# A change to a kernel

A Trainium2 kernel in raw Bass. Each change is traced through the code before it is run; then its result is given, and at the end why.

## The inputs

From the reference program:

~~~python
kernel_name = 'mk_flamingo_gated_d1_seqx_r2_9a48d0'
~~~

The reference program's inputs, by name, type and shape:

~~~text
x: float32 [16, 224, 512]
ctx_1024: float32 [16, 750, 512]
g_xattn: float32 [1]
g_ffn: float32 [1]
L0_ffn_gate_w: float32 [512, 8]
L0_ffn_w1: float32 [8, 512, 256]
L0_ffn_w2: float32 [8, 256, 512]
L0_ffn_w3: float32 [8, 512, 256]
~~~

## The kernel

This version passes the check below. Parts that the changes do not touch are left out, as marked.

~~~python
import concourse.bass as bass
from concourse import mybir
from contextlib import ExitStack
import numpy as np
F32 = mybir.dt.float32
F16 = mybir.dt.float16
I32 = mybir.dt.int32
U32 = mybir.dt.uint32
ALU = mybir.AluOpType
ACT = mybir.ActivationFunctionType
AX = mybir.AxisListType
B, S, D = 16, 224, 512
C = 750
E, HID, TOPK = 8, 256, 2
T = B * S
EPS = 1e-5
X_BITS = 10
TOP = 15
BIAS, MANT = 127, 23
HID_BITS = TOP - 2 * ((D - 1).bit_length() + TOP)
PARTS = ((0, 0), (0, 1), (1, 0))
A_BITS = -(D - 1).bit_length()
E_MIN = BIAS - 127 + TOP
P = 128
TT = S // 2
CR, NC = 125, 6
NQ = NC // 2
CS = CR + 1
KD = D // P
KH = HID // P
EB = T // P
TRASH = E * EB
NB = (T * TOPK) // P + E - 1
PEEL = 3
AHEAD = 2
NBM = NB + AHEAD
RING = 6
assert (NB - AHEAD - 1) % RING == 0
def hold(eng, sem, value):
    eng.wait_ge(sem, value)
    eng.nop(nofuse=True)
def later(i, n):
    return not isinstance(i, int) or i >= n
class Seq:
    def __init__(self, eng, sem, base=0):
        self.eng, self.sem, self.base, self.n = eng, sem, base, 0
    def done(self, ins):
        self.n += 1
        return ins.then_inc(self.sem, 1)
    def hold(self):
        hold(self.eng, self.sem, self.base + self.n)
    def settle(self):
        self.eng.wait_ge(self.sem, self.base + self.n)
def build(nc, x, ctx, g_xattn, g_ffn, gate_w, w1, w2, w3, out):
    xf_dram = nc.dram_tensor("xf_rows", (T + P, D), F32).ap()
    table = nc.dram_tensor("route_table", ((TRASH + 1) * P, 2), I32).ap()
    st = ExitStack()
    with st:
        def sb(name, shape, dt=F32):
            return st.enter_context(nc.sbuf_tensor(name, shape, dt))
        def ps(name, shape, dt=F32):
            return st.enter_context(nc.psum_tensor(name, shape, dt))
        def sem(name):
            return st.enter_context(nc.semaphore(name))
        w13 = sb("w13", [P, E * KD * 2 * 2 * HID], F16)
        w2s = sb("w2s", [P, E * KH * 2 * D], F16)
        w_raw = sb("w_raw", [P, KD * HID])
        w_max = sb("w_max", [P, 1])
        w_gmax = sb("w_gmax", [P, 1])
        w_exp = sb("w_exp", [P, 1], I32)
        w_expf = sb("w_expf", [P, 1])
        w_s = sb("w_s", [P, 1], I32)
        w_inv = sb("w_inv", [P, 3, E], I32)
        w1_s = sb("w1_s", [P, E])
        q_tmp = sb("q_tmp", [P, 2, E])
        Q = sb("Q", [P, E * 3])
# ... lines 77 to 84 left out
        tok = sb("tok", [TT, 2])
# ... lines 86 to 89 left out
        ctx_raw = sb("ctx_raw", [P, NC, D])
        ctx_part = [[sb(f"ctx_part{u}{h}", [CR, NC, D], F16) for h in range(2)] for u in range(2)]
        ctxT_buf = [sb(f"ctxT{u}", [P, 2 * KD * NC * CS], F16) for u in range(2)]
        ctxT = [b[:, :].rearrange("p (g c) -> p g c", g=2 * KD) for b in ctxT_buf]
        ctx_max = sb("ctx_max", [P, 1])
        ctx_gmax = sb("ctx_gmax", [P, 1])
        ctx_exp = sb("ctx_exp", [P, 1], I32)
        ctx_expf = sb("ctx_expf", [P, 1])
        ctx_s = [sb(f"ctx_s{u}", [P, 1], I32) for u in range(2)]
        ctx_inv = sb("ctx_inv", [P, 1], I32)
# ... lines 100 to 111 left out
        mv1 = sb("mv1", [TT, 2, 2])
# ... lines 113 to 120 left out
        M = sb("M", [TT, 2, E])
        R = sb("R", [TT, 2, E])
        dl = sb("dl", [TT, 2, E])
        ex = sb("ex", [TT, 2, E])
        sm = sb("sm", [TT, 2])
        rs = sb("rs", [TT, 2])
        pos_e = sb("pos_e", [TT, 2, E])
        pos_o = sb("pos_o", [TT, 2, TOPK, E])
        pos_f = sb("pos_f", [TT, 2 * TOPK])
        pos_i = [sb(f"pos_i{u}", [TT, 2 * TOPK], I32) for u in range(2)]
        route = [sb(f"route{u}", [TT, 2, TOPK, 2], I32) for u in range(2)]
# ... lines 132 to 151 left out
        bank = [ps(f"bank{n}", [P, 512]) for n in range(8)]
# ... lines 153 to 158 left out
        pool_seq = sem("pool_seq")
        dve_seq = sem("dve_seq")
        tanh_ready = sem("tanh_ready")
        table_ready = sem("table_ready")
        x_loaded = [sem(f"x_loaded{u}") for u in range(2)]
        ctx_loaded = [sem(f"ctx_loaded{q}") for q in range(NQ)]
        ctx_max_ready, ctx_gmax_ready, ctx_scaled = (sem(n) for n in ("ctx_max_ready", "ctx_gmax_ready", "ctx_scaled"))
        ctx_high, ctx_split = sem("ctx_high"), sem("ctx_split")
        a_high, a_split, xn_high = sem("a_high"), sem("a_split"), sem("xn_high")
        w_loaded, w_max_ready, w_gmax_ready, w_scaled = (sem(n) for n in ("w_loaded", "w_max_ready", "w_gmax_ready", "w_scaled"))
        w_high, w_split, q_ready, cols_ready = (sem(n) for n in ("w_high", "w_split", "q_ready", "cols_ready"))
        ctxT_made, ctxT_ready = sem("ctxT_made"), sem("ctxT_ready")
        h_made, a_ready, attn_part = sem("h_made"), sem("a_ready"), sem("attn_part")
# ... lines 172 to 174 left out
        mv1_ready, mv2_ready, rstd1_ready, rstd2_ready = (sem(n) for n in ("mv1_ready", "mv2_ready", "rstd1_ready", "rstd2_ready"))
        logits_made, mask_ready, rank_made, pos_read = (sem(n) for n in ("logits_made", "mask_ready", "rank_made", "pos_read"))
        dl_ready, ex_ready = sem("dl_ready"), sem("ex_ready")
        route_ready = sem("route_ready")
# ... lines 179 to 190 left out
        added = sem("added")
        def batches(eng, body, seq=None, steps=0):
            for i in range(PEEL):
                body(i, i % 2, i // 2)
            pairs = (B - 1 - PEEL) // 2
            with eng.Fori(0, pairs) as it:
                if seq:
                    total, seq.base, seq.n = seq.base + seq.n, it * steps + (seq.base + seq.n), 0
                body(it * 2 + PEEL, PEEL % 2, it + PEEL // 2)
                body(it * 2 + (PEEL + 1), (PEEL + 1) % 2, it + (PEEL + 1) // 2)
                if seq:
                    assert seq.n == steps, seq.n
            if seq:
                seq.base, seq.n = total + pairs * steps, 0
            body(B - 1, (B - 1) % 2, (B - 1) // 2)
        def weight_at(kind, e, part):
            if kind == 2:
                return w2s[:, bass.ds(e * (KH * 2 * D), KH * 2 * D)].rearrange("p (k h n) -> p k h n", k=KH, h=2)[:, :, part, :]
            return w13[:, bass.ds(e * (KD * 4 * HID), KD * 4 * HID)].rearrange("p (k h n) -> p k h n", k=KD, h=2)[:, :, part, kind * HID:(kind + 1) * HID]
        def first_matrix(body, i, u, h):
            if not later(i, 1):
                body(0, 2, E - 1)
            elif u:
                body(h * 3 + 1, 0, h)
            else:
                body(h * 3, 2, h - 1)
        def second_matrix(body, i, u, h):
            if u:
                body(h * 3 + 2, 1, h)
# ... lines 220 to 228 left out
            def load_x(i, u):
                sp.dma_start(x_sb[u][:, :, :], x[bass.ds(i * S, S), :].rearrange("(t p) d -> p t d", p=TT)).then_inc(x_loaded[u], 16)
            def load_ctx(i, q):
                sp.dma_start(ctx_raw[0:CR, 2 * q:2 * q + 2, :],
                             ctx[bass.ds(i * C + 2 * q * CR, 2 * CR), :].rearrange("(c p) d -> p c d", p=CR)).then_inc(ctx_loaded[q], 16)
# ... lines 234 to 253 left out
            def store_rows(j):
                sp.wait_ge(x2_ready, j * 2 + 2)
                sp.dma_start(out[bass.ds(j * S, S), :].rearrange("(t p) d -> p t d", p=TT), x2[:, :, :]).then_inc(x2_stored, 16)
            def store_norm(j):
                sp.wait_ge(xf_ready, j * 2 + 2)
                sp.dma_start(xf_dram[bass.ds(j * S, S), :].rearrange("(t p) d -> p t d", p=TT), xf[:, :, :]).then_inc(xf_stored, 16)
            def step(i, u, h, load_two=True):
                last = isinstance(i, int) and i == B - 1
                if later(i, 1):
                    store_rows(i - 1)
                    if not last:
                        load_x(i + 1, 1 - u)
                    store_norm(i - 1)
                if load_two:
                    for q in range(NQ - 1):
                        sp.wait_ge(ctx_split, i * NQ + (NQ + q + 1))
                        load_ctx(i + 2, q)
                second_matrix(load_weight, i, u, h)
                if load_two:
                    sp.wait_ge(ctx_split, i * NQ + 2 * NQ)
                    load_ctx(i + 2, NQ - 1)
                if not last:
                    first_matrix(load_weight, i + 1, 1 - u, h + u)
# ... lines 277 to 305 left out
        def _(pool):
# ... lines 307 to 319 left out
            seq.done(g.iota(init_i, pattern=[[1, TRASH + 1]], base=0, channel_multiplier=TRASH + 1))
            seq.done(g.memset(init_t[:, :, :], 0))
            seq.hold()
            seq.done(g.memset(ctx_max[:, :], 0.0))
            seq.done(g.affine_select(out=ident[:, :], in_=ident[:, :], compare_op=ALU.not_equal, fill=1.0, base=0, pattern=[[-1, P]], channel_multiplier=1))
            seq.done(g.affine_select(out=lower[:, :], in_=lower[:, :], compare_op=ALU.is_gt, fill=0.0, base=0, pattern=[[1, TT]], channel_multiplier=-1))
            seq.hold()
            seq.done(g.tensor_copy(ident16[:, :], ident[:, :]))
            def inv_std(mv, at, ready, out_ready, n):
                hold(pool, ready, n)
                seq.done(g.tensor_scalar(ve[:, at:at + 2], mv[:, :, 1], EPS, None, ALU.add))
                seq.hold()
                g.tensor_tensor(rstd[:, at:at + 2], ve[:, at:at + 2], neg_half[:, at:at + 2], ALU.pow).then_inc(out_ready, 1)
            def max_over_partitions(dst, src, ready, out_ready, n):
                hold(pool, ready, n)
                g.partition_all_reduce(dst, src, P, bass.bass_isa.ReduceOp.max).then_inc(out_ready, 1)
            def weight_max(n, kind, e):
                max_over_partitions(w_gmax[:, :], w_max[:, :], w_max_ready, w_gmax_ready, n + 1)
            def exps(j):
                hold(pool, dl_ready, j + 1)
                g.tensor_tensor(ex[:, :, :].rearrange("p t e -> p (t e)"), euler[:, :], dl[:, :, :].rearrange("p t e -> p (t e)"), ALU.pow).then_inc(ex_ready, 1)
            def send_routes(j, v):
                hold(pool, route_ready, j + 1)
                for t in range(2):
                    for k in range(TOPK):
                        m = t * TOPK + k
                        g.indirect_dma_start(out=table, out_offset=bass.IndirectOffsetOnAxis(ap=pos_i[v][:, m:m + 1], axis=0),
                                             in_=route[v][:, t, k, :], in_offset=None).then_inc(routed[v], 16)
            max_over_partitions(ctx_gmax[:, :], ctx_max[:, :], ctx_max_ready, ctx_gmax_ready, 1)
            inv_std(mv1, 0, mv1_ready, rstd1_ready, 1)
            pool.wait_ge(table_ready, 48)
            def step(i, u, h):
                last = isinstance(i, int) and i == B - 1
                if later(i, 1):
                    inv_std(mv2, 2, mv2_ready, rstd2_ready, i)
                if later(i, 2):
                    send_routes(i - 2, u)
                first_matrix(weight_max, i, u, h)
                if not last:
                    max_over_partitions(ctx_gmax[:, :], ctx_max[:, :], ctx_max_ready, ctx_gmax_ready, i + 2)
                    inv_std(mv1, 0, mv1_ready, rstd1_ready, i + 2)
                second_matrix(weight_max, i, u, h)
                if later(i, 1):
                    exps(i - 1)
            batches(pool, step, seq, 4)
            inv_std(mv2, 2, mv2_ready, rstd2_ready, B)
            send_routes(B - 2, (B - 2) % 2)
            exps(B - 1)
            send_routes(B - 1, (B - 1) % 2)
            pool.wait_ge(phase2, 1)
            for v in range(2):
                pool.wait_ge(routed[v], 16 * 2 * TOPK * B // 2)
            def gather(b, n, lap):
                hold(pool, meta_loaded[n], lap * 16 + 16)
                g.indirect_dma_start(out=xg[n % 2], out_offset=None, in_=xf_dram,
                                     in_offset=bass.IndirectOffsetOnAxis(ap=meta[n][:, 0:1], axis=0)).then_inc(gathered[n % 2], 16)
            def scatter(b, n):
                pool.wait_ge(y_ready, b + 1)
                if not (isinstance(b, int) and b == 0):
                    hold(pool, added, b * 16)
                g.indirect_dma_start(out=out, out_offset=bass.IndirectOffsetOnAxis(ap=meta[n][:, 0:1], axis=0),
                                     in_=y_sb[n % 2], in_offset=None, compute_op=ALU.add).then_inc(added, 16)
            for b in range(AHEAD):
                gather(b, b, 0)
# ... lines 384 to 394 left out
        def _(act):
            a = nc.scalar
            act.wait_ge(small_loaded, 48)
            a.activation(g_tanh[:, :], g_raw[:, :], ACT.Tanh).then_inc(tanh_ready, 1)
            def ctx_high_part(i, u, q):
                if q == 0:
                    hold(act, ctx_scaled, i + 1)
                    if later(i, 2):
                        act.wait_ge(attn_part, i * NQ - NQ)
                c = slice(2 * q, 2 * q + 2)
                a.activation(ctx_part[u][0][:, c, :], ctx_raw[0:CR, c, :], ACT.Copy, scale=ctx_s[u][0:CR, :].bitcast(F32)).then_inc(ctx_high, 1)
            def ctxT_out(i, u, c):
                act.wait_ge(ctxT_made, i * NC + c + 1)
                a.activation(ctxT[u][:, :, c * CS:c * CS + CR], T_half[c % 2], ACT.Copy).then_inc(ctxT_ready, 1)
            def gelu(i, u, q):
                n, m = i * NQ + q, (u + q) % 2
                act.wait_ge(h_made, n + 1)
                if later(i, 1) or q == 2:
                    act.wait_ge(a_split, n - 1)
                a.activation(a_f[m][:, :], H_ps[m][0:CR, 0:2 * S], ACT.Gelu_apprx_tanh, scale=h_s[u][0:CR, :]).then_inc(a_ready, 1)
                act.wait_ge(a_ready, n + 1)
                if later(i, 1):
                    act.wait_ge(attn_part, n + 1 - NQ)
                a.activation(a_part[0][:, 2 * q:2 * q + 2, :].rearrange("p c s -> p (c s)"), a_f[m][:, :], ACT.Copy, scale=a_s[u][0:CR, :]).then_inc(a_high, 1)
            def xfT_out(idx, t):
                act.wait_ge(small_made, idx + 1)
                a.activation(xfT[:, t, :, :], X_ps[:, 0:KD * TT].rearrange("p (k r) -> p k r", k=KD), ACT.Copy).then_inc(small_ready, 1)
            def xnT_high(idx, u, t):
                act.wait_ge(small_made, idx + 1)
                a.activation(xnT[u][:, 0, :, t * TT:(t + 1) * TT], X_ps[:, 0:KD * TT].rearrange("p (k r) -> p k r", k=KD), ACT.Copy, scale=2.0 ** X_BITS).then_inc(xn_high, 1)
            def weight_high(n, kind, e):
                hold(act, w_scaled, n + 1)
                a.activation(weight_at(kind, e, 0), w_raw[:, :].rearrange("p (k n) -> p k n", k=(KD, KD, KH)[kind]), ACT.Copy, scale=w_s[:, :].bitcast(F32)).then_inc(w_high, 1)
            for q in range(NQ):
                ctx_high_part(0, 0, q)
            for c in range(NC):
                ctxT_out(0, 0, c)
            for t in range(2):
                xnT_high(t, 0, t)
            act.wait_ge(table_ready, 48)
            def step(i, u, h):
                last = isinstance(i, int) and i == B - 1
                gelu(i, u, 0)
                gelu(i, u, 1)
                if later(i, 1):
                    xfT_out(i * 4, 0)
                gelu(i, u, 2)
                if later(i, 1):
                    xfT_out(i * 4 + 1, 1)
                if not last:
                    ctx_high_part(i + 1, 1 - u, 0)
                    ctx_high_part(i + 1, 1 - u, 1)
                first_matrix(weight_high, i, u, h)
                if not last:
                    for c in range(2):
                        ctxT_out(i + 1, 1 - u, c)
                    ctx_high_part(i + 1, 1 - u, 2)
                    for t in range(2):
                        xnT_high(i * 4 + 2 + t, 1 - u, t)
                    for c in range(2, NC):
                        ctxT_out(i + 1, 1 - u, c)
                second_matrix(weight_high, i, u, h)
            batches(act, step)
            for t in range(2):
                xfT_out((B - 1) * 4 + 2 + t, t)
            def rows_high(b, u):
                act.wait_ge(xgT_made, b + 1)
                a.activation(xgT[u][0], T_ps[u][:, :], ACT.Copy, scale=2.0 ** X_BITS).then_inc(xgT_high, 1)
            def hid_high(b):
                act.wait_ge(hhT_made, b + 1)
                a.activation(hhT[0], bank[6][:, 0:KH * P], ACT.Copy).then_inc(hhT_high, 1)
            rows_high(0, 0)
            def y_out(b, u):
                act.wait_ge(y_made, b + 1)
                if not (isinstance(b, int) and b < 2):
                    act.wait_ge(added, (b - 1) * 16)
                a.activation(y_sb[u], O_ps[u][:, :], ACT.Copy, scale=cols[u][:, 1:2]).then_inc(y_ready, 1)
            def step2(b, n, lap):
# ... lines 473 to 475 left out
                rows_high(b + 1, 1 - u)
                act.wait_ge(cols_ready, b + 1)
                act.wait_ge(up_made, b + 1)
                if not first_:
                    act.wait_ge(hh_ready, b)
# ... lines 481 to 487 left out
        def _(dve):
            v = nc.vector
            seq = Seq(dve, dve_seq)
            dve.wait_ge(pool_seq, POOL_START)
            seq.done(v.tensor_scalar(init_i, init_i, P - 1, None, ALU.bitwise_and))
            seq.settle()
            v.tensor_scalar(init_t[:, :, 0], init_i, float(T), None, ALU.add).then_inc(consts, 1)
            def norm_stats(src, mv, ready):
                for t in range(2):
                    seq.done(v.bn_stats(stats[:, t, :], src[:, t, :]))
                seq.hold()
                for t in range(2):
                    last = v.bn_aggr(mv[:, t, :], stats[:, t, :])
                    if t == 0:
                        seq.done(last)
                last.then_inc(ready, 1)
            def scale_from(gmax, exp, expf, inv, s):
                seq.done(v.tensor_scalar(exp, gmax.bitcast(I32), MANT, None, ALU.logical_shift_right))
                seq.settle()
                seq.done(v.tensor_scalar(expf, exp, float(E_MIN), float(1 << MANT), ALU.max, ALU.mult))
                seq.settle()
                seq.done(v.tensor_scalar(inv, expf, float((TOP - 1) << MANT), None, ALU.subtract))
                return v.tensor_scalar(s, expf, -1.0, float((2 * BIAS + TOP - 1) << MANT), ALU.mult, ALU.add)
            def context_max(i):
                for q in range(NQ):
                    dve.wait_ge(ctx_loaded[q], i * 16 + 16)
                v.tensor_reduce(ctx_max[0:CR, :], ctx_raw[0:CR, :, :], AX.XY, ALU.max, apply_absolute_value=True).then_inc(ctx_max_ready, 1)
            def context_scale(i, u):
                dve.wait_ge(ctx_gmax_ready, i + 1)
                seq.done(scale_from(ctx_gmax[:, :], ctx_exp[:, :], ctx_expf[:, :], ctx_inv[:, :], ctx_s[u][:, :]))
                seq.settle()
                inv = ctx_inv[:, :].bitcast(F32)
                seq.done(v.tensor_scalar(a_s[u][:, :], ctx_s[u][:, :].bitcast(F32), 2.0 ** A_BITS, None, ALU.mult))
                seq.done(v.tensor_scalar(o_s[u][:, :], inv, inv, g_tanh[:, 0:1], ALU.mult, ALU.mult))
                seq.settle()
                seq.done(v.tensor_scalar(o_s[u][:, :], o_s[u][:, :], 2.0 ** -A_BITS, None, ALU.mult))
                seq.settle()
                v.tensor_scalar(h_s[u][:, :], inv, 2.0 ** -X_BITS, None, ALU.mult).then_inc(ctx_scaled, 1)
            def context_low(i, u, q):
                dve.wait_ge(ctx_high, i * NQ + q + 1)
                c = slice(2 * q, 2 * q + 2)
                v.scalar_tensor_tensor(ctx_part[u][1][:, c, :], ctx_raw[0:CR, c, :], ctx_s[u][0:CR, :].bitcast(F32), ctx_part[u][0][:, c, :],
                                       ALU.mult, ALU.subtract).then_inc(ctx_split, 1)
            def a_low(i, u, q):
                m = (u + q) % 2
                dve.wait_ge(a_high, i * NQ + q + 1)
                c = slice(2 * q, 2 * q + 2)
                high, low = (a_part[h][:, c, :].rearrange("p c s -> p (c s)") for h in range(2))
                v.scalar_tensor_tensor(low, a_f[m][:, :], a_s[u][0:CR, :], high, ALU.mult, ALU.subtract).then_inc(a_split, 1)
            def stats1(i, u, n_x):
                dve.wait_ge(x_loaded[u], n_x)
                norm_stats(x_sb[u], mv1, mv1_ready)
            def norm1(i, u):
                dve.wait_ge(mv1_ready, i + 1)
                dve.wait_ge(rstd1_ready, i + 1)
                if later(i, 1):
                    dve.wait_ge(small_made, i * 4 - 4 if later(i, 2) else 2)
                for t in range(2):
                    v.tensor_scalar(xn[:, t, :], x_sb[u][:, t, :], mv1[:, t, 0:1], rstd[:, t:t + 1], ALU.subtract, ALU.mult).then_inc(xn_ready, 1)
            def xnT_low(i, idx, u, t):
                dve.wait_ge(xn_high, i * 2 + t + 1)
                src = X_ps[:, 0:KD * TT].rearrange("p (k r) -> p k r", k=KD)
                high, low = (xnT[u][:, h, :, t * TT:(t + 1) * TT] for h in range(2))
                v.scalar_tensor_tensor(low, src, 2.0 ** X_BITS, high, ALU.mult, ALU.subtract).then_inc(small_ready, 1)
            def residual(j, u):
                dve.wait_ge(attn_part, j * NQ + NQ)
                if later(j, 1):
                    dve.wait_ge(x2_stored, j * 16)
                for t in range(2):
                    v.scalar_tensor_tensor(x2[:, t, :], O_ps[t][0:TT, :], o_s[u][0:TT, :], x_sb[u][:, t, :], ALU.mult, ALU.add).then_inc(x2_ready, 1)
                dve.wait_ge(x2_ready, j * 2 + 2)
                norm_stats(x2, mv2, mv2_ready)
            def norm2(j):
                dve.wait_ge(mv2_ready, j + 1)
                dve.wait_ge(rstd2_ready, j + 1)
                if later(j, 1):
                    dve.wait_ge(xf_stored, j * 16)
                    dve.wait_ge(small_made, j * 4 + 2)
                for t in range(2):
                    v.tensor_scalar(xf[:, t, :], x2[:, t, :], mv2[:, t, 0:1], rstd[:, 2 + t:3 + t], ALU.subtract, ALU.mult).then_inc(xf_ready, 1)
            def route_top(j):
                dve.wait_ge(logits_made, j + 1)
                seq.done(v.tensor_copy(lg[:, :, :].rearrange("p t e -> p (t e)"), lg_ps))
                seq.hold()
                for t in range(2):
                    seq.done(v.max(mx[:, t, :], lg[:, t, :]))
                seq.hold()
                for t in range(2):
                    seq.done(v.max_index(ix[:, t, :], mx[:, t, :], lg[:, t, :]))
                for t in range(2):
                    ins = v.tensor_scalar(dl[:, t, :], mx[:, t, :], mx[:, t, 0:1], None, ALU.subtract)
                    if t == 0:
                        seq.done(ins)
                ins.then_inc(dl_ready, 1)
                seq.settle()
                seq.done(v.tensor_copy(ixf[:, :, :], ix[:, :, 0:TOPK]))
                seq.settle()
                for t in range(2):
                    for k in range(TOPK):
                        seq.done(v.tensor_scalar(oh[:, t, k, :], iota_e[:, :], ixf[:, t, k:k + 1], None, ALU.is_equal))
                seq.settle()
                seq.done(v.tensor_tensor(M[:, :, :], oh[:, :, 0, :], oh[:, :, 1, :], ALU.add))
                seq.settle()
                v.tensor_tensor(R[:, 1, :], R[:, 0, :], M[:, 0, :], ALU.add).then_inc(mask_ready, 1)
            def route_scores(j, u, hj):
                dve.wait_ge(ex_ready, j + 1)
                seq.done(v.reduce_sum(sm[:, :], ex[:, :, :], AX.X))
                seq.settle()
                seq.done(v.reciprocal(rs[:, :], sm[:, :]))
                if later(j, 2):
                    dve.wait_ge(routed[u], hj * (16 * 2 * TOPK))
                for k in range(TOPK):
                    seq.done(v.tensor_copy(route[u][:, :, k, 0], tok[:, :]))
                seq.settle()
                for t in range(2):
                    seq.done(v.tensor_scalar(route[u][:, t, :, 1].bitcast(F32), ex[:, t, 0:TOPK], rs[:, t:t + 1], None, ALU.mult))
                seq.done(v.tensor_scalar(tok[:, :], tok[:, :], float(S), None, ALU.add))
            def route_pos(j, u):
                dve.wait_ge(rank_made, j + 1)
                seq.done(v.tensor_tensor(R[:, 0, :], R[:, 1, :], M[:, 1, :], ALU.add))
                for t in range(2):
                    ins = v.tensor_tensor(pos_e[:, t, :], rk_ps[:, t * E:(t + 1) * E], ebase[:, :], ALU.add)
                    if t == 0:
                        seq.done(ins)
                ins.then_inc(pos_read, 1)
                dve.wait_ge(pos_read, j + 1)
                seq.settle()
                for k in range(TOPK):
                    seq.done(v.tensor_tensor(pos_o[:, :, k, :], pos_e[:, :, :], oh[:, :, k, :], ALU.mult))
                seq.settle()
                seq.done(v.reduce_sum(pos_f[:, :], pos_o[:, :, :, :].rearrange("p t k e -> p (t k) e"), AX.X))
                seq.settle()
                v.tensor_copy(pos_i[u][:, :], pos_f[:, :]).then_inc(route_ready, 1)
            def weight_max(n, kind, e):
                dve.wait_ge(w_loaded, n * 16 + 16)
                v.tensor_reduce(w_max[:, :], w_raw[:, :], AX.X, ALU.max, apply_absolute_value=True).then_inc(w_max_ready, 1)
            def weight_scale(n, kind, e):
                dve.wait_ge(w_gmax_ready, n + 1)
                scale_from(w_gmax[:, :], w_exp[:, :], w_expf[:, :], w_inv[:, kind, bass.ds(e, 1)], w_s[:, :]).then_inc(w_scaled, 1)
                if kind == 0:
                    dve.wait_ge(w_scaled, n + 1)
                    seq.done(v.tensor_copy(w1_s[:, bass.ds(e, 1)], w_s[:, :].bitcast(F32)))
            def weight_low(n, kind, e):
                dve.wait_ge(w_high, n + 1)
                part = [weight_at(kind, e, h) for h in range(2)]
                v.scalar_tensor_tensor(part[1], w_raw[:, :].rearrange("p (k n) -> p k n", k=(KD, KD, KH)[kind]), w_s[:, :].bitcast(F32), part[0],
                                       ALU.mult, ALU.subtract).then_inc(w_split, 1)
            dve.wait_ge(tanh_ready, 1)
            context_max(0)
            stats1(0, 0, 16)
            context_scale(0, 0)
            context_low(0, 0, 0)
# ... lines 640 to 644 left out
            def step(i, u, h):
                last = isinstance(i, int) and i == B - 1
                j, w = i - 1, 1 - u
                if later(i, 1):
                    residual(j, w)
                a_low(i, u, 0)
                if later(i, 1):
                    norm2(j)
                if later(i, 2):
                    route_pos(i - 2, u)
                first_matrix(weight_max, i, u, h)
                if not last:
                    context_max(i + 1)
                a_low(i, u, 1)
                if not last:
                    stats1(i + 1, w, (h + u) * 16 + 16)
                    context_scale(i + 1, w)
                first_matrix(weight_scale, i, u, h)
                a_low(i, u, 2)
                if not last:
                    context_low(i + 1, w, 0)
                    norm1(i + 1, w)
                    context_low(i + 1, w, 1)
                first_matrix(weight_low, i, u, h)
                if not last:
                    xnT_low(i + 1, i * 4 + 2, w, 0)
                    context_low(i + 1, w, 2)
                    xnT_low(i + 1, i * 4 + 3, w, 1)
                second_matrix(weight_max, i, u, h)
                if later(i, 1):
                    route_top(j)
                second_matrix(weight_scale, i, u, h)
                if later(i, 1):
                    route_scores(j, w, h if u else h - 1)
                second_matrix(weight_low, i, u, h)
            batches(dve, step, seq, DVE_STEPS)
            residual(B - 1, 1)
            norm2(B - 1)
            route_pos(B - 2, 0)
            route_top(B - 1)
            route_scores(B - 1, 1, (B - 1) // 2)
            route_pos(B - 1, 1)
            def one(ins):
                seq.done(ins)
                seq.settle()
# ... lines 690 to 716 left out
            def rows_low(b, u):
                dve.wait_ge(xgT_high, b + 1)
                v.scalar_tensor_tensor(xgT[u][1], T_ps[u][:, :], 2.0 ** X_BITS, xgT[u][0], ALU.mult, ALU.subtract).then_inc(xgT_ready, 1)
# ... lines 720 to 742 left out
        def _(pe):
            t_ = nc.tensor
            pe.wait_ge(pool_seq, POOL_START)
            def trans_ctx(i, u, c):
                n = i * NC + c
                pe.wait_ge(ctx_split, i * NQ + c // 2 + 1)
                if later(i, 1) or c >= 2:
                    pe.wait_ge(ctxT_ready, n - 1)
                for h in range(2):
                    for k in range(KD):
                        ins = t_.transpose(T_half[c % 2][:, h * KD + k, :], ctx_part[u][h][:, c, k * P:(k + 1) * P], ident16[0:CR, 0:CR])
                ins.then_inc(ctxT_made, 1)
# ... lines 755 to 760 left out
            def scores(i, u, q):
                n, m = i * NQ + q, (u + q) % 2
                if q == 0:
                    pe.wait_ge(small_ready, i * 4 if later(i, 1) else 2)
                pe.wait_ge(ctxT_ready, i * NC + 2 * q + 2)
                if later(i, 1) or q == 2:
                    pe.wait_ge(a_ready, n - 1)
                for c in (2 * q, 2 * q + 1):
                    dst = H_ps[m][0:CR, (c % 2) * S:(c % 2 + 1) * S]
                    for j, (k, (hc, hx)) in enumerate((k, part) for k in range(KD) for part in PARTS):
                        ins = t_.matmul(dst, ctxT[u][:, hc * KD + k, c * CS:c * CS + CR], xnT[u][:, hx, k, :], start=j == 0, stop=j == KD * len(PARTS) - 1)
                ins.then_inc(h_made, 1)
            def attend(i, u, q):
                pe.wait_ge(a_split, i * NQ + q + 1)
                if q == 0 and later(i, 1):
                    pe.wait_ge(x2_ready, i * 2)
                for c in (2 * q, 2 * q + 1):
                    for t in range(2):
                        for ha, hc in PARTS:
                            ins = t_.matmul(O_ps[t][0:TT, :], a_part[ha][:, c, t * TT:(t + 1) * TT], ctx_part[u][hc][:, c, :],
                                            start=c == 0 and (ha, hc) == PARTS[0], stop=c == NC - 1 and (ha, hc) == PARTS[-1])
                ins.then_inc(attn_part, 1)
            def rows_norm2(j, idx, t):
                pe.wait_ge(xf_ready, j * 2 + t + 1)
                small_trans(idx, xf[:, t, :])
            def rows_norm1(i, idx, t):
                pe.wait_ge(xn_ready, i * 2 + t + 1)
                small_trans(idx, xn[:, t, :])
            def logits(j):
                pe.wait_ge(small_ready, 4 * B if isinstance(j, int) and j == B - 1 else j * 4 + 6)
                if later(j, 1):
                    pe.wait_ge(pos_read, j)
                for t in range(2):
                    for k in range(KD):
                        ins = t_.matmul(lg_ps[:, t * E:(t + 1) * E], xfT[:, t, k, :], gate[:, k, :], start=k == 0, stop=k == KD - 1)
                ins.then_inc(logits_made, 1)
            def rank(j):
                pe.wait_ge(mask_ready, j + 1)
                t_.matmul(rk_ps, lower[:, :], M[:, :, :].rearrange("p t e -> p (t e)"), start=True, stop=False)
                t_.matmul(rk_ps, ones[:, 0:TT], R[:, :, :].rearrange("p t e -> p (t e)"), start=False, stop=True).then_inc(rank_made, 1)
            pe.wait_ge(small_loaded, 48)
            for c in range(NC):
                trans_ctx(0, 0, c)
            for t in range(2):
                rows_norm1(0, t, t)
            def step(i, u, h):
                last = isinstance(i, int) and i == B - 1
                scores(i, u, 0)
                if later(i, 2):
                    rank(i - 2)
                scores(i, u, 1)
                attend(i, u, 0)
                if later(i, 1):
                    rows_norm2(i - 1, i * 4, 0)
                scores(i, u, 2)
                if later(i, 1):
                    rows_norm2(i - 1, i * 4 + 1, 1)
                attend(i, u, 1)
                if not last:
                    for c in range(2):
                        trans_ctx(i + 1, 1 - u, c)
                if later(i, 1):
                    logits(i - 1)
                if not last:
                    rows_norm1(i + 1, i * 4 + 2, 0)
                attend(i, u, 2)
                if not last:
                    rows_norm1(i + 1, i * 4 + 3, 1)
                    for c in range(2, NC):
                        trans_ctx(i + 1, 1 - u, c)
# ... lines 831 to 835 left out
            rank(B - 1)
            pe.wait_ge(route_ready, B)
            t_.matmul(cnt_ps, ones[:, :], R[:, 0, :], start=True, stop=True).then_inc(counts_made, 1)
            pe.wait_ge(w_split, 3 * E)
            pe.wait_ge(map_ready, 1)
            def trans_rows(b, u, n_g, first_):
                pe.wait_ge(gathered[u], n_g)
                if not first_:
                    pe.wait_ge(xgT_ready, b - 1)
# ... lines 845 to 871 left out
            def expert(b):
                return pe.value_load(bmap[0:1, 0, bass.ds(b, 1)], min_val=0, max_val=E - 1)
# ... lines 874 to 890 left out
DVE_STEPS = 84
POOL_START = 17
_INS = ['x', 'ctx_1024', 'g_xattn', 'g_ffn', 'L0_ffn_gate_w', 'L0_ffn_w1', 'L0_ffn_w2', 'L0_ffn_w3']
def kernel(**inputs):
# ... lines 895 to 898 left out
    for name in _INS:
# ... lines 900 to 903 left out
        args.append(nc.dram_tensor(f"in_{name}", a.shape, mybir.dt.from_np(a.dtype), kind="ExternalInput").ap())
    args.append(nc.dram_tensor("out_rows", (T + P, D), F32, kind="ExternalOutput").ap())
# ... lines 906 to 909 left out
~~~

## The check

Each version is built for the chip and then run in the instruction-level simulator with its race detector on. The run must end, and the outputs must be finite and agree with the reference within bounds. A version can fail by a data race, a semaphore race, a deadlock, NaN or inf, wrong values, a read of memory that it has not written, or a refusal by the build. The simulator fills memory that was never written with NaN and refuses most reads of bytes that still belong to an earlier tile.

## Change 1, to the kernel above

~~~diff
--- before.py
+++ after.py
@@ -20,7 +20,7 @@
 HID_BITS = TOP - 2 * ((D - 1).bit_length() + TOP)
 PARTS = ((0, 0), (0, 1), (1, 0))
 A_BITS = -(D - 1).bit_length()
-E_MIN = BIAS - 127 + TOP
+ROOT = (BIAS + 1) // 2
 P = 128
 TT = S // 2
 CR, NC = 125, 6
@@ -65,8 +65,8 @@
         w13 = sb("w13", [P, E * KD * 2 * 2 * HID], F16)
         w2s = sb("w2s", [P, E * KH * 2 * D], F16)
         w_raw = sb("w_raw", [P, KD * HID])
-        w_max = sb("w_max", [P, 1])
-        w_gmax = sb("w_gmax", [P, 1])
+        w_sum = sb("w_sum", [P, 1])
+        w_gsum = sb("w_gsum", [P, 1])
         w_exp = sb("w_exp", [P, 1], I32)
         w_expf = sb("w_expf", [P, 1])
         w_s = sb("w_s", [P, 1], I32)
@@ -91,8 +91,8 @@
         ctx_part = [[sb(f"ctx_part{u}{h}", [CR, NC, D], F16) for h in range(2)] for u in range(2)]
         ctxT_buf = [sb(f"ctxT{u}", [P, 2 * KD * NC * CS], F16) for u in range(2)]
         ctxT = [b[:, :].rearrange("p (g c) -> p g c", g=2 * KD) for b in ctxT_buf]
-        ctx_max = sb("ctx_max", [P, 1])
-        ctx_gmax = sb("ctx_gmax", [P, 1])
+        ctx_sum = sb("ctx_sum", [P, 1])
+        ctx_gsum = sb("ctx_gsum", [P, 1])
         ctx_exp = sb("ctx_exp", [P, 1], I32)
         ctx_expf = sb("ctx_expf", [P, 1])
         ctx_s = [sb(f"ctx_s{u}", [P, 1], I32) for u in range(2)]
@@ -162,10 +162,10 @@
         table_ready = sem("table_ready")
         x_loaded = [sem(f"x_loaded{u}") for u in range(2)]
         ctx_loaded = [sem(f"ctx_loaded{q}") for q in range(NQ)]
-        ctx_max_ready, ctx_gmax_ready, ctx_scaled = (sem(n) for n in ("ctx_max_ready", "ctx_gmax_ready", "ctx_scaled"))
+        ctx_sum_ready, ctx_gsum_ready, ctx_scaled = (sem(n) for n in ("ctx_sum_ready", "ctx_gsum_ready", "ctx_scaled"))
         ctx_high, ctx_split = sem("ctx_high"), sem("ctx_split")
         a_high, a_split, xn_high = sem("a_high"), sem("a_split"), sem("xn_high")
-        w_loaded, w_max_ready, w_gmax_ready, w_scaled = (sem(n) for n in ("w_loaded", "w_max_ready", "w_gmax_ready", "w_scaled"))
+        w_loaded, w_sum_ready, w_gsum_ready, w_scaled = (sem(n) for n in ("w_loaded", "w_sum_ready", "w_gsum_ready", "w_scaled"))
         w_high, w_split, q_ready, cols_ready = (sem(n) for n in ("w_high", "w_split", "q_ready", "cols_ready"))
         ctxT_made, ctxT_ready = sem("ctxT_made"), sem("ctxT_ready")
         h_made, a_ready, attn_part = sem("h_made"), sem("a_ready"), sem("attn_part")
@@ -320,7 +320,7 @@
             seq.done(g.iota(init_i, pattern=[[1, TRASH + 1]], base=0, channel_multiplier=TRASH + 1))
             seq.done(g.memset(init_t[:, :, :], 0))
             seq.hold()
-            seq.done(g.memset(ctx_max[:, :], 0.0))
+            seq.done(g.memset(ctx_sum[:, :], 0.0))
             seq.done(g.affine_select(out=ident[:, :], in_=ident[:, :], compare_op=ALU.not_equal, fill=1.0, base=0, pattern=[[-1, P]], channel_multiplier=1))
             seq.done(g.affine_select(out=lower[:, :], in_=lower[:, :], compare_op=ALU.is_gt, fill=0.0, base=0, pattern=[[1, TT]], channel_multiplier=-1))
             seq.hold()
@@ -333,8 +333,8 @@
             def max_over_partitions(dst, src, ready, out_ready, n):
                 hold(pool, ready, n)
                 g.partition_all_reduce(dst, src, P, bass.bass_isa.ReduceOp.max).then_inc(out_ready, 1)
-            def weight_max(n, kind, e):
-                max_over_partitions(w_gmax[:, :], w_max[:, :], w_max_ready, w_gmax_ready, n + 1)
+            def weight_sum(n, kind, e):
+                max_over_partitions(w_gsum[:, :], w_sum[:, :], w_sum_ready, w_gsum_ready, n + 1)
             def exps(j):
                 hold(pool, dl_ready, j + 1)
                 g.tensor_tensor(ex[:, :, :].rearrange("p t e -> p (t e)"), euler[:, :], dl[:, :, :].rearrange("p t e -> p (t e)"), ALU.pow).then_inc(ex_ready, 1)
@@ -345,27 +345,28 @@
                         m = t * TOPK + k
                         g.indirect_dma_start(out=table, out_offset=bass.IndirectOffsetOnAxis(ap=pos_i[v][:, m:m + 1], axis=0),
                                              in_=route[v][:, t, k, :], in_offset=None).then_inc(routed[v], 16)
-            max_over_partitions(ctx_gmax[:, :], ctx_max[:, :], ctx_max_ready, ctx_gmax_ready, 1)
+            max_over_partitions(ctx_gsum[:, :], ctx_sum[:, :], ctx_sum_ready, ctx_gsum_ready, 1)
             inv_std(mv1, 0, mv1_ready, rstd1_ready, 1)
             pool.wait_ge(table_ready, 48)
             def step(i, u, h):
                 last = isinstance(i, int) and i == B - 1
+                if not last:
+                    max_over_partitions(ctx_gsum[:, :], ctx_sum[:, :], ctx_sum_ready, ctx_gsum_ready, i + 2)
                 if later(i, 1):
                     inv_std(mv2, 2, mv2_ready, rstd2_ready, i)
+                first_matrix(weight_sum, i, u, h)
+                if later(i, 2):
+                    exps(i - 2)
+                if not last:
+                    inv_std(mv1, 0, mv1_ready, rstd1_ready, i + 2)
+                second_matrix(weight_sum, i, u, h)
                 if later(i, 2):
                     send_routes(i - 2, u)
-                first_matrix(weight_max, i, u, h)
-                if not last:
-                    max_over_partitions(ctx_gmax[:, :], ctx_max[:, :], ctx_max_ready, ctx_gmax_ready, i + 2)
-                    inv_std(mv1, 0, mv1_ready, rstd1_ready, i + 2)
-                second_matrix(weight_max, i, u, h)
-                if later(i, 1):
-                    exps(i - 1)
             batches(pool, step, seq, 4)
             inv_std(mv2, 2, mv2_ready, rstd2_ready, B)
-            send_routes(B - 2, (B - 2) % 2)
-            exps(B - 1)
-            send_routes(B - 1, (B - 1) % 2)
+            for j in (B - 2, B - 1):
+                exps(j)
+                send_routes(j, j % 2)
             pool.wait_ge(phase2, 1)
             for v in range(2):
                 pool.wait_ge(routed[v], 16 * 2 * TOPK * B // 2)
@@ -396,11 +397,20 @@
             a = nc.scalar
             act.wait_ge(small_loaded, 48)
             a.activation(g_tanh[:, :], g_raw[:, :], ACT.Tanh).then_inc(tanh_ready, 1)
+            def ctx_squares(i, u):
+                for q in range(NQ):
+                    hold(act, ctx_loaded[q], i * 16 + 16)
+                if later(i, 2):
+                    hold(act, attn_part, i * NQ - NQ)
+                a.activation(ctx_part[u][0][:, :, :], ctx_raw[0:CR, :, :], ACT.Square, accum_out=ctx_sum[0:CR, :]).then_inc(ctx_sum_ready, 1)
+            def weight_squares(n, kind, e):
+                hold(act, w_loaded, n * 16 + 16)
+                a.activation(weight_at(kind, e, 0), w_raw[:, :].rearrange("p (k n) -> p k n", k=(KD, KD, KH)[kind]), ACT.Square,
+                             accum_out=w_sum[:, :]).then_inc(w_sum_ready, 1)
             def ctx_high_part(i, u, q):
                 if q == 0:
                     hold(act, ctx_scaled, i + 1)
-                    if later(i, 2):
-                        act.wait_ge(attn_part, i * NQ - NQ)
+                    hold(act, ctx_sum_ready, i + 1)
                 c = slice(2 * q, 2 * q + 2)
                 a.activation(ctx_part[u][0][:, c, :], ctx_raw[0:CR, c, :], ACT.Copy, scale=ctx_s[u][0:CR, :].bitcast(F32)).then_inc(ctx_high, 1)
             def ctxT_out(i, u, c):
@@ -424,7 +434,10 @@
                 a.activation(xnT[u][:, 0, :, t * TT:(t + 1) * TT], X_ps[:, 0:KD * TT].rearrange("p (k r) -> p k r", k=KD), ACT.Copy, scale=2.0 ** X_BITS).then_inc(xn_high, 1)
             def weight_high(n, kind, e):
                 hold(act, w_scaled, n + 1)
+                hold(act, w_sum_ready, n + 1)
                 a.activation(weight_at(kind, e, 0), w_raw[:, :].rearrange("p (k n) -> p k n", k=(KD, KD, KH)[kind]), ACT.Copy, scale=w_s[:, :].bitcast(F32)).then_inc(w_high, 1)
+            act.wait_ge(pool_seq, POOL_START)
+            ctx_squares(0, 0)
             for q in range(NQ):
                 ctx_high_part(0, 0, q)
             for c in range(NC):
@@ -434,16 +447,19 @@
             act.wait_ge(table_ready, 48)
             def step(i, u, h):
                 last = isinstance(i, int) and i == B - 1
+                if not last:
+                    ctx_squares(i + 1, 1 - u)
+                first_matrix(weight_squares, i, u, h)
                 gelu(i, u, 0)
                 gelu(i, u, 1)
+                if not last:
+                    ctx_high_part(i + 1, 1 - u, 0)
+                gelu(i, u, 2)
+                if not last:
+                    ctx_high_part(i + 1, 1 - u, 1)
                 if later(i, 1):
-                    xfT_out(i * 4, 0)
-                gelu(i, u, 2)
-                if later(i, 1):
-                    xfT_out(i * 4 + 1, 1)
-                if not last:
-                    ctx_high_part(i + 1, 1 - u, 0)
-                    ctx_high_part(i + 1, 1 - u, 1)
+                    for t in range(2):
+                        xfT_out(i * 4 + t, t)
                 first_matrix(weight_high, i, u, h)
                 if not last:
                     for c in range(2):
@@ -451,6 +467,8 @@
                     ctx_high_part(i + 1, 1 - u, 2)
                     for t in range(2):
                         xnT_high(i * 4 + 2 + t, 1 - u, t)
+                second_matrix(weight_squares, i, u, h)
+                if not last:
                     for c in range(2, NC):
                         ctxT_out(i + 1, 1 - u, c)
                 second_matrix(weight_high, i, u, h)
@@ -502,19 +520,15 @@
                         seq.done(last)
                 last.then_inc(ready, 1)
             def scale_from(gmax, exp, expf, inv, s):
-                seq.done(v.tensor_scalar(exp, gmax.bitcast(I32), MANT, None, ALU.logical_shift_right))
-                seq.settle()
-                seq.done(v.tensor_scalar(expf, exp, float(E_MIN), float(1 << MANT), ALU.max, ALU.mult))
+                seq.done(v.tensor_scalar(exp, gmax.bitcast(I32), MANT + 1, None, ALU.logical_shift_right))
+                seq.settle()
+                seq.done(v.tensor_scalar(expf, exp, float(ROOT), float(1 << MANT), ALU.add, ALU.mult))
                 seq.settle()
                 seq.done(v.tensor_scalar(inv, expf, float((TOP - 1) << MANT), None, ALU.subtract))
                 return v.tensor_scalar(s, expf, -1.0, float((2 * BIAS + TOP - 1) << MANT), ALU.mult, ALU.add)
-            def context_max(i):
-                for q in range(NQ):
-                    dve.wait_ge(ctx_loaded[q], i * 16 + 16)
-                v.tensor_reduce(ctx_max[0:CR, :], ctx_raw[0:CR, :, :], AX.XY, ALU.max, apply_absolute_value=True).then_inc(ctx_max_ready, 1)
             def context_scale(i, u):
-                dve.wait_ge(ctx_gmax_ready, i + 1)
-                seq.done(scale_from(ctx_gmax[:, :], ctx_exp[:, :], ctx_expf[:, :], ctx_inv[:, :], ctx_s[u][:, :]))
+                dve.wait_ge(ctx_gsum_ready, i + 1)
+                seq.done(scale_from(ctx_gsum[:, :], ctx_exp[:, :], ctx_expf[:, :], ctx_inv[:, :], ctx_s[u][:, :]))
                 seq.settle()
                 inv = ctx_inv[:, :].bitcast(F32)
                 seq.done(v.tensor_scalar(a_s[u][:, :], ctx_s[u][:, :].bitcast(F32), 2.0 ** A_BITS, None, ALU.mult))
@@ -555,6 +569,7 @@
                     dve.wait_ge(x2_stored, j * 16)
                 for t in range(2):
                     v.scalar_tensor_tensor(x2[:, t, :], O_ps[t][0:TT, :], o_s[u][0:TT, :], x_sb[u][:, t, :], ALU.mult, ALU.add).then_inc(x2_ready, 1)
+            def stats2(j):
                 dve.wait_ge(x2_ready, j * 2 + 2)
                 norm_stats(x2, mv2, mv2_ready)
             def norm2(j):
@@ -589,20 +604,21 @@
                 seq.done(v.tensor_tensor(M[:, :, :], oh[:, :, 0, :], oh[:, :, 1, :], ALU.add))
                 seq.settle()
                 v.tensor_tensor(R[:, 1, :], R[:, 0, :], M[:, 0, :], ALU.add).then_inc(mask_ready, 1)
-            def route_scores(j, u, hj):
+            def route_scores(j, u):
                 dve.wait_ge(ex_ready, j + 1)
                 seq.done(v.reduce_sum(sm[:, :], ex[:, :, :], AX.X))
                 seq.settle()
                 seq.done(v.reciprocal(rs[:, :], sm[:, :]))
+                for k in range(TOPK):
+                    seq.done(v.tensor_copy(route[u][:, :, k, 0], tok[:, :]))
+                seq.settle()
+                for t in range(2):
+                    seq.done(v.tensor_scalar(route[u][:, t, :, 1].bitcast(F32), ex[:, t, 0:TOPK], rs[:, t:t + 1], None, ALU.mult))
+                seq.settle()
+                v.tensor_scalar(tok[:, :], tok[:, :], float(S), None, ALU.add).then_inc(route_ready, 1)
+            def route_pos(j, u, hj):
                 if later(j, 2):
                     dve.wait_ge(routed[u], hj * (16 * 2 * TOPK))
-                for k in range(TOPK):
-                    seq.done(v.tensor_copy(route[u][:, :, k, 0], tok[:, :]))
-                seq.settle()
-                for t in range(2):
-                    seq.done(v.tensor_scalar(route[u][:, t, :, 1].bitcast(F32), ex[:, t, 0:TOPK], rs[:, t:t + 1], None, ALU.mult))
-                seq.done(v.tensor_scalar(tok[:, :], tok[:, :], float(S), None, ALU.add))
-            def route_pos(j, u):
                 dve.wait_ge(rank_made, j + 1)
                 seq.done(v.tensor_tensor(R[:, 0, :], R[:, 1, :], M[:, 1, :], ALU.add))
                 for t in range(2):
@@ -617,13 +633,10 @@
                 seq.settle()
                 seq.done(v.reduce_sum(pos_f[:, :], pos_o[:, :, :, :].rearrange("p t k e -> p (t k) e"), AX.X))
                 seq.settle()
-                v.tensor_copy(pos_i[u][:, :], pos_f[:, :]).then_inc(route_ready, 1)
-            def weight_max(n, kind, e):
-                dve.wait_ge(w_loaded, n * 16 + 16)
-                v.tensor_reduce(w_max[:, :], w_raw[:, :], AX.X, ALU.max, apply_absolute_value=True).then_inc(w_max_ready, 1)
+                seq.done(v.tensor_copy(pos_i[u][:, :], pos_f[:, :]))
             def weight_scale(n, kind, e):
-                dve.wait_ge(w_gmax_ready, n + 1)
-                scale_from(w_gmax[:, :], w_exp[:, :], w_expf[:, :], w_inv[:, kind, bass.ds(e, 1)], w_s[:, :]).then_inc(w_scaled, 1)
+                dve.wait_ge(w_gsum_ready, n + 1)
+                scale_from(w_gsum[:, :], w_exp[:, :], w_expf[:, :], w_inv[:, kind, bass.ds(e, 1)], w_s[:, :]).then_inc(w_scaled, 1)
                 if kind == 0:
                     dve.wait_ge(w_scaled, n + 1)
                     seq.done(v.tensor_copy(w1_s[:, bass.ds(e, 1)], w_s[:, :].bitcast(F32)))
@@ -633,7 +646,6 @@
                 v.scalar_tensor_tensor(part[1], w_raw[:, :].rearrange("p (k n) -> p k n", k=(KD, KD, KH)[kind]), w_s[:, :].bitcast(F32), part[0],
                                        ALU.mult, ALU.subtract).then_inc(w_split, 1)
             dve.wait_ge(tanh_ready, 1)
-            context_max(0)
             stats1(0, 0, 16)
             context_scale(0, 0)
             context_low(0, 0, 0)
@@ -647,43 +659,44 @@
                 j, w = i - 1, 1 - u
                 if later(i, 1):
                     residual(j, w)
+                    stats2(j)
+                if later(i, 2):
+                    route_top(i - 2)
+                if not last:
+                    context_scale(i + 1, w)
+                first_matrix(weight_scale, i, u, h)
                 a_low(i, u, 0)
                 if later(i, 1):
                     norm2(j)
+                a_low(i, u, 1)
+                if not last:
+                    stats1(i + 1, w, (h + u) * 16 + 16)
+                    context_low(i + 1, w, 0)
                 if later(i, 2):
-                    route_pos(i - 2, u)
-                first_matrix(weight_max, i, u, h)
-                if not last:
-                    context_max(i + 1)
-                a_low(i, u, 1)
-                if not last:
-                    stats1(i + 1, w, (h + u) * 16 + 16)
-                    context_scale(i + 1, w)
-                first_matrix(weight_scale, i, u, h)
+                    route_pos(i - 2, u, h - 1)
                 a_low(i, u, 2)
                 if not last:
-                    context_low(i + 1, w, 0)
+                    context_low(i + 1, w, 1)
                     norm1(i + 1, w)
-                    context_low(i + 1, w, 1)
                 first_matrix(weight_low, i, u, h)
                 if not last:
-                    xnT_low(i + 1, i * 4 + 2, w, 0)
                     context_low(i + 1, w, 2)
-                    xnT_low(i + 1, i * 4 + 3, w, 1)
-                second_matrix(weight_max, i, u, h)
-                if later(i, 1):
-                    route_top(j)
+                    for t in range(2):
+                        xnT_low(i + 1, i * 4 + 2 + t, w, t)
                 second_matrix(weight_scale, i, u, h)
-                if later(i, 1):
-                    route_scores(j, w, h if u else h - 1)
+                if later(i, 2):
+                    route_scores(i - 2, u)
                 second_matrix(weight_low, i, u, h)
             batches(dve, step, seq, DVE_STEPS)
             residual(B - 1, 1)
+            stats2(B - 1)
+            route_top(B - 2)
             norm2(B - 1)
-            route_pos(B - 2, 0)
+            route_pos(B - 2, 0, (B - 2) // 2)
+            route_scores(B - 2, 0)
             route_top(B - 1)
-            route_scores(B - 1, 1, (B - 1) // 2)
-            route_pos(B - 1, 1)
+            route_pos(B - 1, 1, (B - 1) // 2)
+            route_scores(B - 1, 1)
             def one(ins):
                 seq.done(ins)
                 seq.settle()
@@ -796,6 +809,8 @@
                 ins.then_inc(logits_made, 1)
             def rank(j):
                 pe.wait_ge(mask_ready, j + 1)
+                if later(j, 1):
+                    pe.wait_ge(pos_read, j)
                 t_.matmul(rk_ps, lower[:, :], M[:, :, :].rearrange("p t e -> p (t e)"), start=True, stop=False)
                 t_.matmul(rk_ps, ones[:, 0:TT], R[:, :, :].rearrange("p t e -> p (t e)"), start=False, stop=True).then_inc(rank_made, 1)
             pe.wait_ge(small_loaded, 48)
@@ -806,16 +821,16 @@
             def step(i, u, h):
                 last = isinstance(i, int) and i == B - 1
                 scores(i, u, 0)
+                scores(i, u, 1)
+                attend(i, u, 0)
                 if later(i, 2):
                     rank(i - 2)
-                scores(i, u, 1)
-                attend(i, u, 0)
+                scores(i, u, 2)
                 if later(i, 1):
                     rows_norm2(i - 1, i * 4, 0)
-                scores(i, u, 2)
+                attend(i, u, 1)
                 if later(i, 1):
                     rows_norm2(i - 1, i * 4 + 1, 1)
-                attend(i, u, 1)
                 if not last:
                     for c in range(2):
                         trans_ctx(i + 1, 1 - u, c)
~~~

### Trace

1. Hunks in the diff's order.
 - `E_MIN` goes and `ROOT = (BIAS + 1) // 2` = 64 arrives.
 - The SBUF tensors, semaphores and memset of `*_max` become `*_sum`, with the same `[P, 1]` shapes.
 - Pool: the ctx reduction moves to the head of `step`. `exps` and `send_routes` both serve i-2, and the tail changes to match.
 - ACT: new `ctx_squares` and `weight_squares` write `ctx_part[u][0]` / `weight_at(kind, e, 0)` and `accum_out`. There are holds on the sums, and the order in `step` is new.
 - DVE: `scale_from` shifts by 24 and adds 64. The max reductions go, `stats2` is split off, `route_ready` moves from `pos_i` to `tok`, the `routed` wait moves into `route_pos`, and `step` is reordered.
 - PE: `rank` gains a `pos_read` wait and `step` is reordered.

2. Does the new exponent arithmetic keep scaled values in fp16? For a biased exponent E of the sum, k = (E>>1)+64. E=127: sum < 2, root < 1.42, k=127, where the old meaning allows < 2. E=128: root < 2, k=128 allows < 4. The scale is 2^(141-k), so scaled values stay below 2^15. A zero sum gives k=64 and s=2^77, both finite. Products k·2^23 are exact in fp32. This closes.

3. Is precision lost? For unit-normal ctx the sum over 3072 elements is near 2^11.6: E=138, k=133, s=2^8, against about 2^12 before. The low part still resolves 2^-24, so a typical element of 256 keeps over 20 bits. `a_s` becomes 2^-1. `o_s` uses inv², matching both operands. Weights have 1024 elements per partition and lose about three bits of range, which two fp16 parts absorb. Squares of such data do not overflow fp16, and the Trainium skill says the accumulator adds the fp32 results.

4. Who writes `ctx_sum` before Pool reads it? Rows 125-127 come from the memset, rows 0-124 from ACT after `act.wait_ge(pool_seq, POOL_START)`. The Pool start count stays 17, since the memset is only renamed. Overwrite for batch i+1: ACT passed `ctx_scaled` for batch i, which follows Pool's read. `w_sum` is the same through `w_scaled`.

5. Does the dummy output of `ctx_squares(i+1, 1-u)` overwrite live data? Its readers on PE are the attends and transposes of batch i-1. `hold(act, attn_part, i * NQ - NQ)` with i+1 gives 3i, the last attend of i-1. i+1=1 is the first use. The true high part then holds `ctx_sum_ready`, so the two ACT writes are ordered. Weight slots are fresh per matrix, and `w_sum_ready` orders them.

6. Removed DVE waits on `ctx_loaded` and `w_loaded`: `context_low` waits `ctx_high`, which follows ACT's load hold; `weight_low` waits `w_high` likewise. The reload of `ctx_raw` waits `ctx_split`, after the squares. `load_weight` is partly left out.

7. `context_scale(i+1, w)` now runs before `a_low(i)`. It writes the scales of batch i-1's parity. ACT's gelu reads finished before `a_high` 3i, which DVE met in the previous step; `residual` reads `o_s[w]` first, and settles intervene before `o_s` is written. No overlap remains.

8. Counts. DVE: `route_scores` drops 7 to 6 and `route_pos` rises 5 to 6, so 84 per pair stands. Pool: two `inv_std` per step, 4 per pair.

9. `tok` is now signalled through `route_ready`, not `seq`. Is its next read stale? The skill warns that DVE order alone does not make a read-after-write safe. `route_scores(j+1)` waits `ex_ready` j+2; Pool's `exps(j+1)` follows the hold on `route_ready` j+1 in `send_routes(j)`. Step 3: exps(1) comes after send_routes(0) of step 2. Tail: exps(15) comes after send_routes(14). Ordered.

10. `pos_i` is counted by `seq`, and `route_scores` settles before the instruction that raises `route_ready`. `R[:, 0, :]`, read by the final count matmul, is covered too.

11. `routed` wait: i=3 gives h=1, hj=0, j=1, a trivial wait. i=4 gives h=2, hj=1, j=2, value 64, i.e. `send_routes(0)`. i=15: j=13, hj=6. Tail j=14: 7, batches 0 to 12. Each target equals the sends issued so far on that parity, so no other increment can meet it.

12. `ex` and `dl`: `exps(i-2)` holds `dl_ready` i-1, raised after `route_scores(i-3)` settled its reads. `route_top(i-2)` writes `dl` after `ex_ready` i-2 was met. `oh`, `M` and `R` are used by `route_pos` before the next `route_top`.

13. PSUM for logits and ranks (their bank lines are left out): `rank(j)` waits `mask_ready`, after the `lg_ps` copy. `logits(i-1)` waits `pos_read` i-1, the read of rank i-2. Even in one bank the PE writes and DVE reads are kept apart.

14. Cycle check, step 0: squares(1), weight sum 0, Pool, scales, then gelu. There are no routes, and ACT needs the context 1 load, whose startup line is left out.

15. Middle step i: ACT squares need `attn_part` 3i and loads from SP step i-1. Pool reduces, DVE scales, and `a_low` 0 follows gelu 0 from scores 0. PE attend 0, then `rank(i-2)`, needs `route_top(i-2)`, already earlier on DVE. scores 2 needs gelu 0. `norm2` needs Pool's `inv_std(mv2)`, fed by `stats2`. `context_low` 0 needs `ctx_high` 0, placed before gelu 2. `logits(i-1)` needs both `xfT_out`, after gelu 2, and `route_pos(i-2)`, before `a_low` 2. `context_low` 2 needs ACT's third part, after two `ctxT_out` fed by `context_low` 0. The second matrix loads after `context_low` 1, and ACT asks for it after `xnT_high`. No cycle.

16. Last step and tail: i=15 skips the ctx work. DVE then does `route_top(14)`, `norm2(15)`, `route_pos(14)`, `route_scores(14)`; Pool does inv_std, exps(14), send(14). The PE tail is partly left out; a rank(14) there is satisfied by `mask_ready` 15, and logits(15) by `pos_read` 15.

17. `small_ready` at 4i+2: the x-norm increments cannot substitute, since `rows_norm1` still follows `logits` on PE. `small_trans` is left out.

18. Operands: Square with an fp32 SBUF `[P,1]` accumulator is a legal ScalarE form; the fp16 output stays in SBUF.

19. Weighing: no fault was found. The riskiest new access is the uncounted `tok` write, closed by `hold(pool, route_ready, j + 1)` ahead of the next `exps`. The left-out startup and the builder's treatment of `accum_out` remain as residual risk. The forecast is a pass.

Verdict before the run: it passes the check (chance of passing: 80 in 100).

### Result

The version passed the check.

## Why change 1 passed

A near version failed with a data race:

~~~text
PsumBankConflict: PSUM bank conflict (core 0): DVE READ(bank7) and the earlier PE WRITE(bank7) both use PSUM bank 7, partitions 0-31, and nothing orders them: the earlier instruction is PE instruction #2880 and engine DVE is only synchronized with PE instructions through #2872.
Prior Instruction I-4596 :  PE Matmult out=[dt.float32@bank7_set+8:[[512, 112], [1, 8]]] in=[dt.float32@gate_set+24:[[32, 128], [1, 8]], dt.float32@xfT_set+784:[[896, 128], [1, 112]]] start_tensor_calc=False stop_tensor_calc=True tile_size=(128, 128) tile_position=(0, 0)  update:S[logits_made]++1
[cut]
~~~

From that version to this one (the hunks that bear on the fault; 3 others are left out):

~~~diff
--- before.py
+++ after.py
@@ -672,4 +673,6 @@
                     stats1(i + 1, w, (h + u) * 16 + 16)
                     context_low(i + 1, w, 0)
+                if later(i, 2):
+                    route_pos(i - 2, u, h - 1)
                 a_low(i, u, 2)
                 if not last:
@@ -683,6 +686,5 @@
                 second_matrix(weight_scale, i, u, h)
                 if later(i, 2):
-                    route_scores(i - 2, u, h - 1)
-                    route_pos(i - 2, u)
+                    route_scores(i - 2, u)
                 second_matrix(weight_low, i, u, h)
             batches(dve, step, seq, DVE_STEPS)
@@ -801,5 +803,5 @@
                 pe.wait_ge(small_ready, 4 * B if isinstance(j, int) and j == B - 1 else j * 4 + 6)
                 if later(j, 1):
-                    pe.wait_ge(mask_ready, j)
+                    pe.wait_ge(pos_read, j)
                 for t in range(2):
                     for k in range(KD):
~~~

The place most easily broken is the shared rank and logits bank. In step i, `route_pos(i - 2, ...)` reads `rk_ps` while PE goes on to `logits(i - 1)`. The line that orders them is `pe.wait_ge(pos_read, j)` in `logits`: with j = i-1 it demands the read of rank i-2.

The near version had `pe.wait_ge(mask_ready, j)` there. That proves only that `route_top(i - 2)` copied `lg_ps`, not that the ranks were read, and `route_pos` stood after `second_matrix(weight_scale, ...)`. The message names a `logits` matmul (#2880, `logits_made`) against a DVE read of bank 7, with DVE synchronized only through #2872. That gap equals the eight matmuls of one `logits`. The read is likely the `pos_e` add. The trip is likely i=15: earlier trips pass through `xnT_low`, whose transposes follow `logits` on PE, and the last one skips it.

Restoring the wait alone would close a cycle (not run): `xnT_low` needs `rows_norm1`, which follows `logits`, which would need a `route_pos` still behind `xnT_low`. Calling `route_pos` before `a_low(i, u, 2)` avoids it.

The rule, two engines on one bank and quadrant must be ordered, comes from the message and the Trainium skill's PSUM page.

On a chip. No chip run of this version is shown, and a pass in the simulator leaves that open.

The trace in hindsight. The forecast was right. Step 13 decided it: `logits(i-1)` waits `pos_read` i-1, the read of rank i-2. Step 15 supplied the other half, that `route_pos(i-2)` stands before `a_low` 2, so no cycle forms.
The recount holds: 7 to 6 and 5 to 6 counted instructions, `routed` value 64 at i=4, hj=6 at i=15 and 7 for j=14, s=2^8, small_ready 4i+2.

Step 13 left the bank open; the message puts the logits in bank 7 at +8. Steps 6, 14, 16 and 17 leaned on left-out lines (`load_weight`, startup, the PE tail, `small_trans`); the pass settles them, and `accum_out`, for the simulator. Step 19 ranked the `tok` write as riskiest, while the near run failed at the bank.

To carry over. When a PSUM reader is moved later or a wait is swapped, check that a wait ahead of the next writer of the same bank covers that reader's read, and test the last trip, where skipped work removes incidental ordering. Then check that the reader does not stand behind work that needs that writer.
